# Layer 1's turned-score tiles rotate over four PSUM banks once the phase's plain scores are finished

A Trainium2 kernel in raw Bass, reviewed for correctness before it was run.

## The reference

~~~python
import numpy as np
import jax
import jax.numpy as jnp
def _softmax(x, axis=-1):
    return jax.nn.softmax(x, axis=axis)
def _gelu(x):
    return jax.nn.gelu(x, approximate=True)
def _silu(x):
    return jax.nn.silu(x)
def _sigmoid(x):
    return jax.nn.sigmoid(x)
def _layernorm(x, axis=-1, eps=1e-05):
    m = jnp.mean(x, axis=axis, keepdims=True)
    v = jnp.var(x, axis=axis, keepdims=True)
    return (x - m) / jnp.sqrt(v + eps)
def _scatter_add(tgt, idx, src, axis=0):
    return tgt.at[idx].add(src)
def _segment_sum(src, seg, n):
    return jax.ops.segment_sum(src, seg, n)
kernel_name = 'mk_cond_seq_d2_seqx_r4_638fbe'
def setup_inputs(seed: int=0):
    np.random.seed(seed)
    _w = jnp.asarray
    def _rec_inputs():
        import jax
        import jax.numpy as jnp
        _rk = jax.random.key(seed)
        x = -0.0005207 + 1.001 * jax.random.normal(jax.random.fold_in(_rk, 1), (4, 512, 256), jnp.float32)
        _lenS = 512 - jax.random.randint(jax.random.fold_in(_rk, 7), (4,), 0, max(1, 512 // 4) + 1, jnp.int32)
        _lenS2 = 512 - jax.random.randint(jax.random.fold_in(_rk, 8), (4,), 0, max(1, 512 // 4) + 1, jnp.int32)
        itok_B_34_63 = jax.random.randint(jax.random.fold_in(_rk, 12), (4,), 34, 64, jnp.int32)
        fside_Bx16xSxS_0 = -1.47943e-05 + 1.00017 * jax.random.normal(jax.random.fold_in(_rk, 13), (4, 16, 512, 512), jnp.float32)
        condB_gatescore = jax.random.uniform(jax.random.fold_in(_rk, 14), (4,), jnp.float32, 0.0, 0.581427)
        _validS = jnp.arange(512)[None, :] < _lenS[:, None]
        _validS2 = jnp.arange(512)[None, :] < _lenS2[:, None]
        _causal = jnp.tril(jnp.ones((512, 512), dtype=bool))
        mask_Bx1xSxS_bk0 = jnp.logical_not(jnp.broadcast_to(_validS[:, None, None, :], (4, 1, 512, 512)))
        return (x, itok_B_34_63, fside_Bx16xSxS_0, condB_gatescore, mask_Bx1xSxS_bk0)
    x, itok_B_34_63, fside_Bx16xSxS_0, condB_gatescore, mask_Bx1xSxS_bk0 = _rec_inputs()
    def _L0_cond_setup():
        import jax, jax.numpy as jnp
        import numpy as np
        import math
        D_MODEL = 256
        N_HEAD = 16
        HEAD_DIM = D_MODEL // N_HEAD
        D_FF = 1024
        NUM_STEPS = 100.0
        RESCALE = 4000.0
        EPS = 1e-05
        def _sin_emb(t):
            half = D_MODEL // 2
            x = t.astype(jnp.float32) / NUM_STEPS * RESCALE
            freqs = jnp.exp(jnp.arange(half, dtype=jnp.float32) * (-math.log(10000.0) / (half - 1)))
            e = x[:, None] * freqs[None, :]
            return jnp.concatenate([jnp.sin(e), jnp.cos(e)], axis=-1)
        def _ln(x):
            m = jnp.mean(x, axis=-1, keepdims=True)
            v = jnp.var(x, axis=-1, keepdims=True)
            return (x - m) / jnp.sqrt(v + EPS)
        def _gelu2(x):
            return x * jax.nn.sigmoid(1.702 * x)
        key = jax.random.key(seed)
        ks = jax.random.split(key, 24)
        B, S, D, F = (4, 128, D_MODEL, D_FF)
        std = 0.02
        inp = {'src': jax.random.normal(ks[0], (B, S, D), dtype=jnp.float32), 'src_mask': jax.random.randint(ks[1], (B, 1, S, S), 0, 2).astype(bool), 'timestep': jax.random.randint(ks[2], (B,), 0, 100, dtype=jnp.int32), 'attention_bias': jax.random.normal(ks[3], (B, N_HEAD, S, S), dtype=jnp.float32), 'W_ada': jax.random.normal(ks[4], (D, 2 * D), dtype=jnp.float32) * std, 'b_ada': jnp.zeros((2 * D,), dtype=jnp.float32), 'Wq': jax.random.normal(ks[5], (D, D), dtype=jnp.float32) * std, 'bq': jnp.zeros((D,), dtype=jnp.float32), 'Wk': jax.random.normal(ks[6], (D, D), dtype=jnp.float32) * std, 'bk': jnp.zeros((D,), dtype=jnp.float32), 'Wv': jax.random.normal(ks[7], (D, D), dtype=jnp.float32) * std, 'bv': jnp.zeros((D,), dtype=jnp.float32), 'Wo': jax.random.normal(ks[8], (D, D), dtype=jnp.float32) * std, 'bo': jnp.zeros((D,), dtype=jnp.float32), 'W1': jax.random.normal(ks[9], (D, F), dtype=jnp.float32) * std, 'b1': jnp.zeros((F,), dtype=jnp.float32), 'W2': jax.random.normal(ks[10], (F, D), dtype=jnp.float32) * std, 'b2': jnp.zeros((D,), dtype=jnp.float32), 'g2': jnp.ones((D,), dtype=jnp.float32), 'beta2': jnp.zeros((D,), dtype=jnp.float32)}
        return inp
    _L0_cond_all = _L0_cond_setup()
    _L0_cond_in = {k: v for k, v in _L0_cond_all.items() if k in ('W_ada', 'b_ada', 'Wq', 'bq', 'Wk', 'bk', 'Wv', 'bv', 'Wo', 'bo', 'W1', 'b1', 'W2', 'b2', 'g2', 'beta2')}
    del _L0_cond_all
    def _L1_cond_setup():
        import jax, jax.numpy as jnp
        import numpy as np
        D_MODEL = 256
        N_HEADS = 16
        D_HEAD = D_MODEL // N_HEADS
        D_FF = 1024
        EPS = 1e-05
        def layernorm(x, gamma, beta):
            mu = jnp.mean(x, axis=-1, keepdims=True)
            var = jnp.var(x, axis=-1, keepdims=True)
            return (x - mu) * jax.lax.rsqrt(var + EPS) * gamma + beta
        key = jax.random.key(seed)
        ks = jax.random.split(key, 16)
        B, T = (4, 512)
        s = 1.0 / np.sqrt(D_MODEL)
        sf = 1.0 / np.sqrt(D_FF)
        return {'x': jax.random.normal(ks[0], (B, T, D_MODEL), jnp.float32), 'gate_score': jax.random.uniform(ks[1], (B,), jnp.float32), 'Wq': jax.random.normal(ks[2], (D_MODEL, D_MODEL), jnp.float32) * s, 'bq': jnp.zeros((D_MODEL,), jnp.float32), 'Wk': jax.random.normal(ks[3], (D_MODEL, D_MODEL), jnp.float32) * s, 'bk': jnp.zeros((D_MODEL,), jnp.float32), 'Wv': jax.random.normal(ks[4], (D_MODEL, D_MODEL), jnp.float32) * s, 'bv': jnp.zeros((D_MODEL,), jnp.float32), 'Wo': jax.random.normal(ks[5], (D_MODEL, D_MODEL), jnp.float32) * s, 'bo': jnp.zeros((D_MODEL,), jnp.float32), 'W1': jax.random.normal(ks[6], (D_MODEL, D_FF), jnp.float32) * s, 'b1': jnp.zeros((D_FF,), jnp.float32), 'W2': jax.random.normal(ks[7], (D_FF, D_MODEL), jnp.float32) * sf, 'b2': jnp.zeros((D_MODEL,), jnp.float32), 'gamma1': jnp.ones((D_MODEL,), jnp.float32), 'beta1': jnp.zeros((D_MODEL,), jnp.float32), 'gamma2': jnp.ones((D_MODEL,), jnp.float32), 'beta2': jnp.zeros((D_MODEL,), jnp.float32)}
    _L1_cond_all = _L1_cond_setup()
    _L1_cond_in = {k: v for k, v in _L1_cond_all.items() if k in ('Wq', 'bq', 'Wk', 'bk', 'Wv', 'bv', 'Wo', 'bo', 'W1', 'b1', 'W2', 'b2', 'gamma1', 'beta1', 'gamma2', 'beta2')}
    del _L1_cond_all
    return {'x': x, 'itok_B_34_63': itok_B_34_63, 'fside_Bx16xSxS_0': fside_Bx16xSxS_0, 'condB_gatescore': condB_gatescore, 'mask_Bx1xSxS_bk0': mask_Bx1xSxS_bk0, 'L0_cond_W_ada': _L0_cond_in['W_ada'], 'L0_cond_b_ada': _L0_cond_in['b_ada'], 'L0_cond_Wq': _L0_cond_in['Wq'], 'L0_cond_bq': _L0_cond_in['bq'], 'L0_cond_Wk': _L0_cond_in['Wk'], 'L0_cond_bk': _L0_cond_in['bk'], 'L0_cond_Wv': _L0_cond_in['Wv'], 'L0_cond_bv': _L0_cond_in['bv'], 'L0_cond_Wo': _L0_cond_in['Wo'], 'L0_cond_bo': _L0_cond_in['bo'], 'L0_cond_W1': _L0_cond_in['W1'], 'L0_cond_b1': _L0_cond_in['b1'], 'L0_cond_W2': _L0_cond_in['W2'], 'L0_cond_b2': _L0_cond_in['b2'], 'L0_cond_g2': _L0_cond_in['g2'], 'L0_cond_beta2': _L0_cond_in['beta2'], 'L1_cond_Wq': _L1_cond_in['Wq'], 'L1_cond_bq': _L1_cond_in['bq'], 'L1_cond_Wk': _L1_cond_in['Wk'], 'L1_cond_bk': _L1_cond_in['bk'], 'L1_cond_Wv': _L1_cond_in['Wv'], 'L1_cond_bv': _L1_cond_in['bv'], 'L1_cond_Wo': _L1_cond_in['Wo'], 'L1_cond_bo': _L1_cond_in['bo'], 'L1_cond_W1': _L1_cond_in['W1'], 'L1_cond_b1': _L1_cond_in['b1'], 'L1_cond_W2': _L1_cond_in['W2'], 'L1_cond_b2': _L1_cond_in['b2'], 'L1_cond_gamma1': _L1_cond_in['gamma1'], 'L1_cond_beta1': _L1_cond_in['beta1'], 'L1_cond_gamma2': _L1_cond_in['gamma2'], 'L1_cond_beta2': _L1_cond_in['beta2']}
def reference(x, itok_B_34_63, fside_Bx16xSxS_0, condB_gatescore, mask_Bx1xSxS_bk0, L0_cond_W_ada, L0_cond_b_ada, L0_cond_Wq, L0_cond_bq, L0_cond_Wk, L0_cond_bk, L0_cond_Wv, L0_cond_bv, L0_cond_Wo, L0_cond_bo, L0_cond_W1, L0_cond_b1, L0_cond_W2, L0_cond_b2, L0_cond_g2, L0_cond_beta2, L1_cond_Wq, L1_cond_bq, L1_cond_Wk, L1_cond_bk, L1_cond_Wv, L1_cond_bv, L1_cond_Wo, L1_cond_bo, L1_cond_W1, L1_cond_b1, L1_cond_W2, L1_cond_b2, L1_cond_gamma1, L1_cond_beta1, L1_cond_gamma2, L1_cond_beta2):
    import jax
    import jax.numpy as jnp
    def _L0_cond_ref(src, src_mask, timestep, attention_bias, W_ada, b_ada, Wq, bq, Wk, bk, Wv, bv, Wo, bo, W1, b1, W2, b2, g2, beta2):
        import jax, jax.numpy as jnp
        import numpy as np
        import math
        D_MODEL = 256
        N_HEAD = 16
        HEAD_DIM = D_MODEL // N_HEAD
        D_FF = 1024
        NUM_STEPS = 100.0
        RESCALE = 4000.0
        EPS = 1e-05
        def _sin_emb(t):
            half = D_MODEL // 2
            x = t.astype(jnp.float32) / NUM_STEPS * RESCALE
            freqs = jnp.exp(jnp.arange(half, dtype=jnp.float32) * (-math.log(10000.0) / (half - 1)))
            e = x[:, None] * freqs[None, :]
            return jnp.concatenate([jnp.sin(e), jnp.cos(e)], axis=-1)
        def _ln(x):
            m = jnp.mean(x, axis=-1, keepdims=True)
            v = jnp.var(x, axis=-1, keepdims=True)
            return (x - m) / jnp.sqrt(v + EPS)
        def _gelu2(x):
            return x * jax.nn.sigmoid(1.702 * x)
        B, S, D = src.shape
        emb = jax.nn.silu(_sin_emb(timestep)) @ W_ada + b_ada
        scale, shift = jnp.split(emb[:, None, :], 2, axis=-1)
        x = _ln(src) * (1.0 + scale) + shift
        q = (x @ Wq + bq).reshape(B, S, N_HEAD, HEAD_DIM).transpose(0, 2, 1, 3)
        k = (x @ Wk + bk).reshape(B, S, N_HEAD, HEAD_DIM).transpose(0, 2, 1, 3)
        v = (x @ Wv + bv).reshape(B, S, N_HEAD, HEAD_DIM).transpose(0, 2, 1, 3)
        scores = jnp.einsum('bhqd,bhkd->bhqk', q / math.sqrt(HEAD_DIM), k)
        scores = scores + attention_bias
        scores = jnp.where(src_mask, -jnp.inf, scores.astype(jnp.float32))
        probs = jax.nn.softmax(scores, axis=-1).astype(v.dtype)
        ctx = jnp.einsum('bhqk,bhkd->bhqd', probs, v)
        ctx = ctx.transpose(0, 2, 1, 3).reshape(B, S, D)
        x = x + (ctx @ Wo + bo)
        h = _ln(x) * g2 + beta2
        ff = _gelu2(h @ W1 + b1) @ W2 + b2
        return x + ff
    def _L1_cond_ref(x, gate_score, Wq, bq, Wk, bk, Wv, bv, Wo, bo, W1, b1, W2, b2, gamma1, beta1, gamma2, beta2):
        import jax, jax.numpy as jnp
        import numpy as np
        D_MODEL = 256
        N_HEADS = 16
        D_HEAD = D_MODEL // N_HEADS
        D_FF = 1024
        EPS = 1e-05
        def layernorm(x, gamma, beta):
            mu = jnp.mean(x, axis=-1, keepdims=True)
            var = jnp.var(x, axis=-1, keepdims=True)
            return (x - mu) * jax.lax.rsqrt(var + EPS) * gamma + beta
        B, T, C = x.shape
        h = layernorm(x, gamma1, beta1)
        Q = (h @ Wq + bq).reshape(B, T, N_HEADS, D_HEAD).transpose(0, 2, 1, 3)
        K = (h @ Wk + bk).reshape(B, T, N_HEADS, D_HEAD).transpose(0, 2, 1, 3)
        V = (h @ Wv + bv).reshape(B, T, N_HEADS, D_HEAD).transpose(0, 2, 1, 3)
        scores = jnp.einsum('bhqd,bhkd->bhqk', Q, K) / np.sqrt(D_HEAD)
        causal = jnp.tril(jnp.ones((T, T), dtype=bool))
        scores = jnp.where(causal, scores, -jnp.inf)
        attn = jax.nn.softmax(scores, axis=-1)
        ctx = jnp.einsum('bhqk,bhkd->bhqd', attn, V)
        ctx = ctx.transpose(0, 2, 1, 3).reshape(B, T, C)
        attn_out = ctx @ Wo + bo
        x1 = x + attn_out
        h2 = layernorm(x1, gamma2, beta2)
        ff = jax.nn.gelu(h2 @ W1 + b1, approximate=False) @ W2 + b2
        x2 = x1 + ff
        g = gate_score[:, None, None]
        return x + g * (x2 - x)
    x = _L0_cond_ref(x, mask_Bx1xSxS_bk0, itok_B_34_63, fside_Bx16xSxS_0, L0_cond_W_ada, L0_cond_b_ada, L0_cond_Wq, L0_cond_bq, L0_cond_Wk, L0_cond_bk, L0_cond_Wv, L0_cond_bv, L0_cond_Wo, L0_cond_bo, L0_cond_W1, L0_cond_b1, L0_cond_W2, L0_cond_b2, L0_cond_g2, L0_cond_beta2)
    x = _L1_cond_ref(x, condB_gatescore, L1_cond_Wq, L1_cond_bq, L1_cond_Wk, L1_cond_bk, L1_cond_Wv, L1_cond_bv, L1_cond_Wo, L1_cond_bo, L1_cond_W1, L1_cond_b1, L1_cond_W2, L1_cond_b2, L1_cond_gamma1, L1_cond_beta1, L1_cond_gamma2, L1_cond_beta2)
    return x
_drawn_inputs = setup_inputs
def setup_inputs(seed=0):
    import zlib
    import numpy as np
    out = dict(_drawn_inputs(seed))
    spreads = {'L0_cond_b_ada': (0.0, 0.1),
     'L0_cond_bq': (0.0, 0.8),
     'L0_cond_bk': (0.0, 2.0),
     'L0_cond_bv': (0.0, 0.275),
     'L0_cond_bo': (0.0, 0.1),
     'L0_cond_b1': (0.0, 0.1),
     'L0_cond_b2': (0.0, 0.1),
     'L0_cond_g2': (1.0, 0.6),
     'L0_cond_beta2': (0.0, 0.768),
     'L1_cond_bq': (0.0, 0.8),
     'L1_cond_bk': (0.0, 2.0),
     'L1_cond_bv': (0.0, 0.355),
     'L1_cond_bo': (0.0, 0.383),
     'L1_cond_b1': (0.0, 0.648),
     'L1_cond_b2': (0.0, 0.462),
     'L1_cond_gamma1': (1.0, 0.6),
     'L1_cond_beta1': (0.0, 0.334),
     'L1_cond_gamma2': (1.0, 0.58),
     'L1_cond_beta2': (0.0, 0.63)}
    factors = {'fside_Bx16xSxS_0': 8.0, 'L0_cond_Wq': 8.0, 'L0_cond_Wk': 8.0, 'L0_cond_Wv': 3.067}
    for name, (base, spread) in spreads.items():
        noise = np.random.default_rng([zlib.crc32(name.encode()), seed]).standard_normal(out[name].shape)
        drawn = base * np.exp(spread * noise) if base else spread * noise
        out[name] = jnp.asarray(drawn.astype(out[name].dtype))
    for name, factor in factors.items():
        out[name] = (out[name] * factor).astype(out[name].dtype)
    return out
~~~

## The kernel before

This version passed the check below.

Parts that the change does not touch are left out, as marked.

~~~python
import math
from collections import namedtuple
from contextlib import ExitStack
import numpy as np
import concourse.bass as bass
from concourse import mybir
F32 = mybir.dt.float32
BF16 = mybir.dt.bfloat16
U8 = mybir.dt.uint8
I32 = mybir.dt.int32
ALU = mybir.AluOpType
ACT = mybir.ActivationFunctionType
AX_X = mybir.AxisListType.X
P = 128
B, S, D = 4, 512, 256
H, DH, F = 16, 16, 1024
T = S // P
C = D // P
FC = F // P
G = 4
NG = H // G
QW = 32
PARTS = 3
VW = DH + 1
Q_ROLE = [0, 0, 1, 0, 2, 1]
K_ROLE = [0, 1, 0, 2, 0, 1]
ROLES = len(Q_ROLE)
ROWS = DH * ROLES
SHIFT = ROWS + PARTS
QSCALE = DH ** -0.5
EPS = 1e-5
BIG = 1e37
GELU_K = 1.702
NUM_STEPS, RESCALE = 100.0, 4000.0
ROUND = 12582912.0
TWO_PI_HI, TWO_PI_MID = 6.28125, 0.0019350051879882812
TWO_PI_LO = float(2 * np.pi - TWO_PI_HI - TWO_PI_MID)
PI_IN = 3.1415925
ATT = [(0, 0), (0, 1), (1, 0), (0, 2), (1, 1), (0, 3), (1, 2), (1, 3)]
STEPS = H * T
CHUNKS = 3
E_TILES = {0: STEPS, 1: H * CHUNKS}
PV_TILES = {0: 2 * H, 1: H}
RING = 12
AHEAD = 3
MASK_AHEAD = 6
LAG = 8
Y_SLOTS = 4 * (H + LAG)
KEEP = 6
VALUES_AT = 2
P1_AT = {0: 0, 3: 512, 1: 640, 2: 1024}
P1 = 1280
CHUNK_TILES = [(0,), (3, 1), (2,)]
LAST = 10 ** 6
NORMS = [(0, 0, 0), (0, 1, 0), (0, 0, 1), (1, 0, 0), (0, 1, 1), (0, 2, 0), (1, 0, 1), (1, 1, 0), (0, 2, 1), (0, 3, 0),
         (1, 1, 1), (1, 2, 0), (0, 3, 1), (1, 3, 0), (1, 2, 1), (1, 3, 1)]
Plan = namedtuple("Plan", "tail turn out late ln2 t2 ffn f1 step f2 per early g1 g_step g2 g_per pre ln ada t1 qk qk_by v",
                  defaults=(None,) * 23)
PLANS = {
    ("start", 0): Plan(pre=(0, 0), ln=0, ada=0, t1=2, qk=4, qk_by=2, v=(12, 14)),
    ("X", -1): Plan(pre=(0, 1), ln=2, ada=6, t1=12, qk=14, qk_by=2),
    ("X", 0): Plan(tail=(0, 0), turn=5, out=(9, 10), late=(0, 1, (3, 4)), ln2=13, t2=19,
                   ffn=(0, 0), f1=(20, 21, 23, 24, 26, 27, 29, 30), step=0, f2=(33, 40), per=2.5,
                   pre=(1, 0), ln=48, t1=54, qk=56, qk_by=2, v=(64, 66)),
    ("Y", 0): Plan(tail=(0, 1), turn=5, out=(9, 10), ln2=13, t2=20,
                   pre=(0, 2), ln=22, ada=22, t1=30, qk=33, qk_by=3, v=(46, 48)),
    ("X", 1): Plan(tail=(1, 0), turn=4, out=(9, 12), ln2=15, t2=28,
                   ffn=(0, 1), f1=(1, 3, 5, 7, 10, 13, 15, 17), step=1, f2=(19, 29), per=2,
                   pre=(1, 1), ln=38, t1=44, qk=46, qk_by=2, v=(54, 56)),
    ("Y", 1): Plan(tail=(0, 2), turn=5, out=(9, 12), ln2=15, t2=32,
                   ffn=(1, 0), f1=(1, 3, 5, 7, 10, 13, 15, 17), step=1, f2=(20, 33), per=1.5,
                   pre=(0, 3), ln=22, ada=19, t1=45, qk=49, qk_by=4, v=(66, 70)),
    ("X", 2): Plan(tail=(1, 1), turn=4, out=(9, 12), ln2=15, t2=28,
                   ffn=(0, 2), f1=(1, 3, 5, 7, 10, 13, 15, 17), step=1, f2=(19, 29), per=2,
                   pre=(1, 2), ln=38, t1=44, qk=46, qk_by=2, v=(54, 56)),
    ("Y", 2): Plan(tail=(0, 3), turn=5, out=(9, 12), ln2=15, t2=28,
                   ffn=(1, 1), f1=(1, 3, 5, 7, 10, 13, 15, 17), step=1, f2=(19, 29), per=2,
                   early=(0, 3), g1=(38, 40, 41, 43, 44, 46, 47, 49), g_step=0, g2=(52, 59), g_per=2.5,
                   pre=(1, 3), ln=67, t1=73, qk=75, qk_by=2),
    ("Y", 3): Plan(tail=(1, 2), turn=5, out=(9, 10), late=(1, 3, (3, 4)), ln2=13, t2=19,
                   ffn=(1, 2), f1=(20, 21, 23, 24, 26, 27, 29, 30), step=0, f2=(33, 48), per=1.2),
    ("end", 3): Plan(tail=(1, 3), turn=1, out=(5, 6), ln2=9, t2=15,
                     ffn=(1, 3), f1=(17, 18, 19, 20, 21, 22, 23, 24), step=0, f2=(30, 40), per=2),
}
def bank_starts():
    for at in PLANS.values():
        starts = []
        if at.late:
            starts += [(at.late[2][i], 0, (*at.late[:2], "V", i, "v")) for i in range(2)]
        if at.tail:
            starts += [(at.out[i], 0, (*at.tail, "O", i, "v")) for i in range(2)]
# ... lines 92 to 108 left out
PHASES = [key for key in PLANS if key[0] in "XY"]
BANKS = list(bank_starts())
BANK_NO = {key[:4]: n for n, key in enumerate(BANKS)}
def second_slot(at, start, n, per):
    kind = next(key[0] for key in PLANS if PLANS[key] is at)
    room = [s for s in range(start, start + 40) if kind != "X" or s >= STEPS or s % (2 * G) != VALUES_AT]
    return room[int(n / per)]
def place(l, b):
    return ATT.index((l, b))
def s_no(l, b, i):
    return STEPS * place(l, b) + i
def e_no(l, b, i):
    return sum(E_TILES[k] for k, _ in ATT[:place(l, b)]) + i
def pv_no(l, b, i):
# ... lines 123 to 130 left out
def masked_by_vector(b, s):
    return b == 0 and s % 4 == 1
def masks(b, s, vector):
    return sum(masked_by_vector(c, i) == vector for c in range(b + 1) for i in range(s + 1 if c == b else STEPS))
# ... lines 135 to 145 left out
def w_loads(n):
    return sum(i == 0 or ATT[i][0] != ATT[i - 1][0] for i in range(n + 1))
class Stream:
    def __init__(self, work):
        self.work = work
        self.due = next(work, None)
    def upto(self, slot):
        while self.due is not None and self.due <= slot:
            self.due = next(self.work, None)
def all_upto(streams, slot):
# ... lines 156 to 161 left out
def two_layers(nc, a, out):
# ... lines 163 to 170 left out
    VECTORS = [(0, "bq", C), (0, "bk", C), (1, "bq", C), (1, "bk", C), (0, "b1", FC), (0, "g2", C), (0, "beta2", C),
               (1, "b1", FC), (1, "gamma2", C), (1, "beta2", C), (1, "gamma1", C), (1, "beta1", C)]
    N_COLS = sum(n for _, _, n in VECTORS)
    ROW_AT = {v[:2]: sum(n for _, _, n in VECTORS[:i]) for i, v in enumerate(VECTORS)}
    N_SWAPPED = 4 * C
    COL_AT = {v: at + (N_COLS if v[1] in ("bq", "bk") else 0) for v, at in ROW_AT.items()}
    GAMMA2 = ["g2", "gamma2"]
    with ExitStack() as ctx:
        def sb(name, shape, dt=F32):
            return ctx.enter_context(nc.sbuf_tensor(name, shape, dt))
        def ps(name, shape, dt=F32):
            return ctx.enter_context(nc.psum_tensor(name, shape, dt))
        def sem(name):
            return ctx.enter_context(nc.semaphore(name))
# ... lines 185 to 205 left out
        mv = sb("mv", [P, T, 2])
        var_eps, rstd, neg_half = (sb(n, [P, T]) for n in ("var_eps", "rstd", "neg_half"))
        craw = sb("craw", [P, S])
        ctxn = sb("ctxn", [P, T, P])
        ctxd = sb("ctxd", [P, C, S])
        inv_sum = sb("inv_sum", [P, T, G])
        q6 = sb("q6", [P, H, S], BF16)
        k6 = sb("k6", [P, H, S], BF16)
        vx = [sb(f"vx{l}", [P, T, VW * H + QW - VW]) for l in range(2)]
        tiles = sb("tiles", [P, RING, S])
        rmax = [sb(f"rmax{l}", [P, STEPS]) for l in range(2)]
        rneg = sb("rneg", [P, 2, G * T])
        mparts = sb("mparts", [P, 2, PARTS, G * T], BF16)
        mT = sb("mT", [PARTS * G * T, 2, P], BF16)
        prob = sb("prob", [P, G * T * S + 256])
        work = sb("work", [P, 4096])
        mask_u8 = sb("mask_u8", [P, T, S], U8)
        junk = sb("junk", [P, 2, S], BF16)
        prob0 = prob[:, 0:G * T * S].rearrange("p (x g k q) -> p x g k q", x=2, g=G, k=T)
        prob1 = prob[:, 0:KEEP * P1].rearrange("p (s n) -> p s n", n=P1)
        gT = work[:, :].rearrange("p (f n) -> p f n", f=FC)
        rem = work[:, 0:1024].rearrange("p (x n) -> p x n", x=2)
        part = work[:, 1024:4096].bitcast(BF16).rearrange("p (c x w n) -> p c x w n", c=C, x=2, w=PARTS)
        raw = [res[B - 1 - l][:, :, :].rearrange("p (x c) d -> p x c d", x=2) for l in range(2)]
        wada = prob[:, 0:1024].rearrange("p (c n) -> p c n", c=C)
        bada = prob[0:B, 1024:1536]
        emb = prob[:, 1536:1600].rearrange("p (i x b) -> p i x b", i=8, x=2)
        vec = prob[0:N_COLS, 1664:1792]
        swapped = prob[0:N_SWAPPED, 1792:1920]
        psS = ps("psS", [P, 2, S])
        psE = ps("psE", [P, 2, S])
        psC = ps("psC", [P, S])
        psM = ps("psM", [P, S])
        psD = ps("psD", [P, 2, S])
        def col(l, name, i):
            at = COL_AT[l, name] + i
            return cols[:, at:at + 1]
        def tile(b, s):
            return tiles[:, (b * STEPS + s) % RING, :]
        ada_in, vec_in, rows_in, made, embed, embed_act = (sem(n) for n in (
            "ada_in", "vec_in", "rows_in", "made", "embed", "embed_act"))
        step_in, ones_set, turned_vec = sem("step_in"), sem("ones_set"), sem("turned_vec")
        ada_filled, ada_ready, ada4_ready, cols_filled, cols_ready, small_ready = (sem(n) for n in (
            "ada_filled", "ada_ready", "ada4_ready", "cols_filled", "cols_ready", "small_ready"))
        qk_in, w_in, wo_in = ([sem(f"{n}{l}") for l in range(2)] for n in ("qk_in", "w_in", "wo_in"))
        w1_in, w2_in, wq_scaled = sem("w1_in"), sem("w2_in"), sem("wq_scaled")
        x_in, mask_in, mask_ready = [sem(f"x_in{b}") for b in range(B)], sem("mask_in"), sem("mask_ready")
        tile_in = [sem(f"tile_in{i}") for i in range(RING)]
        masked_p, masked_v, shifted_a, shifted_v = (sem(n) for n in ("masked_p", "masked_v", "shifted_a", "shifted_v"))
        s_filled, s_drained, e_filled, e_done = (sem(n) for n in ("s_filled", "s_drained", "e_filled", "e_done"))
        pv_done, raw_ready, raw_turned, ctx_normed, ctx_turned, ctx_ready = (sem(n) for n in (
            "pv_done", "raw_ready", "raw_turned", "ctx_normed", "ctx_turned", "ctx_ready"))
        mparts_ready, m_filled, m_drained, m_rows = (sem(n) for n in ("mparts_ready", "m_filled", "m_drained", "m_rows"))
        d_filled, drained_a, drained_v = (sem(n) for n in ("d_filled", "drained_a", "drained_v"))
        high_ready, parts_ready, sig_ready = sem("high_ready"), sem("parts_ready"), sem("sig_ready")
        roles_in = [sem(f"roles_in{c}") for c in range(C)]
        diagonal_done = sem("diagonal_done")
        v_step, stats_ready, rstd_ready, norm_ready = (sem(n) for n in ("v_step", "stats_ready", "rstd_ready", "norm_ready"))
        bo_added, b2_added, x1_set, x1_sub, x1_b2 = (sem(n) for n in ("bo_added", "b2_added", "x1_set", "x1_sub", "x1_b2"))
        y_ready, y_out = sem("y_ready"), sem("y_out")
        N_ADA, N_VEC, N_ROWS = 16 * 2, 16 * len(VECTORS), 16 * 7
        N_MADE, N_EMBED, N_SMALL = 7, 15, 3
        N_ROLES = 16 * 2 * ROLES
        def wait_bank(eng, l, b, kind, i):
            eng.wait_ge(d_filled, BANK_NO[l, b, kind, i] + 1)
        def wait_emptied(eng, l, b, kind, i):
            n = BANK_NO[l, b, kind, i]
            eng.wait_ge(drained_a if BANKS[n][4] == "a" else drained_v, emptied(n))
        def wait_shifted(eng, b, s):
            eng.wait_ge(shifted_v if shifted_by_vector(s) else shifted_a, shifts(b, s))
        block = ctx.enter_context(nc.Block())
        @block.sync
        def _(sp):
            def load_tile(n):
                if n >= RING:
                    sp.wait_ge(e_filled, e_no(0, (n - RING) // STEPS, (n - RING) % STEPS) + 1)
                h, t = tile_of(n % STEPS)
                sp.dma_start(tiles[:, n % RING, :], bias_dram[n // STEPS * H + h, t]).then_inc(tile_in[n % RING], 16)
# ... lines 284 to 289 left out
            def load_w1(n):
                if n >= len(ATT) or (n and ATT[n][0] == ATT[n - 1][0]):
                    return
                if n:
                    wait_bank(sp, *ATT[n - 1], "F1", FC - 1)
                sp.dma_start(w1[:, :, :], par[ATT[n][0]]["W1"].rearrange("(c p) n -> p c n", p=P)).then_inc(w1_in, 16)
            def load_w2(n):
                if n >= len(ATT) or (n and ATT[n][0] == ATT[n - 1][0]):
                    return
                if n:
                    wait_bank(sp, *ATT[n - 1], "F2", 1)
                sp.dma_start(w2[:, :, :], par[ATT[n][0]]["W2"].rearrange("(c p) n -> p c n", p=P)).then_inc(w2_in, 16)
            def to_roles(l, b, c):
                sp.wait_ge(parts_ready, 4 * place(l, b) + 2 * c + 2)
                if place(l, b):
                    pl, pb = ATT[place(l, b) - 1]
                    if pl:
                        sp.wait_ge(e_filled, e_no(1, pb, CHUNKS * H // C * (c + 1)))
                    else:
                        sp.wait_ge(s_filled, s_no(0, pb, STEPS // C * (c + 1)))
                for x, (dst, roles) in enumerate(((q6, Q_ROLE), (k6, K_ROLE))):
                    for r, w in enumerate(roles):
                        sp.dma_start(dst[r:ROWS:ROLES, c * H // C:(c + 1) * H // C, :], part[:, c, x, w, :]).then_inc(roles_in[c], 16)
            def max_rows(b, g):
                sp.wait_ge(m_drained, b * NG + g + 1)
                for w in range(PARTS):
                    sp.dma_start(q6[ROWS + w:ROWS + w + 1, g * G:(g + 1) * G, :], mT[w * G * T:(w + 1) * G * T, g % 2, :]).then_inc(m_rows, 16)
            def store(b):
                sp.wait_ge(y_ready, 2 * (b + 1))
# ... lines 319 to 417 left out
        def _(pool):
# ... lines 419 to 465 left out
            def diagonal(b, h):
                pool.wait_ge(e_done, e_no(1, b, CHUNKS * (h + 1)))
                at = h % KEEP * P1
                for blocks in (prob[:, at:at + 2048].rearrange("p (i n) -> p i n", i=2)[:, :, 0:P],
                               prob[:, at + 512:at + 768].rearrange("p (i n) -> p i n", i=2)):
# ... lines 471 to 502 left out
            pool.wait_ge(bo_added, 1)
            pool.memset(k6[ROWS:SHIFT, :, :], 1.0).then_inc(ones_set, 1)
            pool.wait_ge(ones_set, 3)
            swap_columns(1)
            for kind, b in PHASES:
# ... lines 508 to 517 left out
                else:
                    for slot in range(Y_SLOTS):
                        u, i = divmod(slot, 4)
                        if u >= LAG and i == 3:
                            diagonal(b, u - LAG)
                        all_upto(dense, slot)
                    the_rest(dense, Y_SLOTS)
                    set_x1(b)
                    if b + 2 < B:
                        for s in range(MASK_AHEAD):
                            add_mask(b + 2, s)
            dense = streams(PLANS["end", B - 1])
            the_rest(dense, 0)
        @block.scalar
        def _(act):
            act.wait_ge(embed, N_EMBED)
            act.activation(emb[:, 4, :, :], emb[:, 3, :, :], ACT.Sin).then_inc(embed_act, 1)
            act.wait_ge(embed_act, 1)
            act.activation(emb[:, 5, :, :], emb[:, 4, :, :], ACT.Exp, scale=-1.0).then_inc(embed_act, 1)
            def from_max(b, s):
                if shifted_by_vector(s):
                    return
                act.wait_ge(s_drained, s_no(0, b, s) + 1)
                act.activation(tile(b, s), tile(b, s), ACT.Identity, scale=-1.0, bias=rmax[0][:, s:s + 1]).then_inc(shifted_a, 1)
            def exp0(b, s):
                part_no, j = s // (2 * G), s % (2 * G) // 2
                if s % (2 * G) == 0:
                    same = part_no >= 2 or b == 1
                    act.wait_ge(pv_done, pv_no(0, b, T * (part_no - 1)) if same else pv_no(0, b, 0))
                act.wait_ge(e_filled, e_no(0, b, s) + 1)
                act.activation(prob0[:, part_no % 2, j, :, s % 2 * P:(s % 2 + 1) * P],
                               psE[:, e_no(0, b, s) % 2, :].rearrange("p (k q) -> p k q", k=T), ACT.Exp, scale=-1.0).then_inc(e_done, 1)
            def exp1(b, h, p):
                if h < KEEP:
                    act.wait_ge(pv_done, pv_no(1, b, 0))
                else:
                    act.wait_ge(pv_done, pv_no(1, b, T * ((h - KEEP) // G + 1)))
                n = e_no(1, b, CHUNKS * h + p)
                act.wait_ge(e_filled, n + 1)
                lo = P1_AT[CHUNK_TILES[p][0]]
                hi = P1_AT[CHUNK_TILES[p][-1]] + S - CHUNK_TILES[p][-1] * P
                act.activation(prob1[:, h % KEEP, lo:hi], psE[:, n % 2, 0:hi - lo], ACT.Exp).then_inc(e_done, 1)
            def keep_context(l, b, g):
                act.wait_ge(pv_done, pv_no(l, b, PV_TILES[l] // NG * (g + 1)))
                if group_no(l, b, g):
                    act.wait_ge(raw_turned, group_no(l, b, g))
                act.activation(craw[:, :], psC[:, :], ACT.Copy).then_inc(raw_ready, 1)
            def keep_channels(l, b, c):
                act.wait_ge(ctx_turned, C * place(l, b) + c + 1)
                if place(l, b):
                    wait_bank(act, *ATT[place(l, b) - 1], "O", 1)
                act.activation(ctxd[:, c, :], psM[:, :], ACT.Copy).then_inc(ctx_ready, 1)
            def max_out(b, g):
                act.wait_ge(m_filled, b * NG + g + 1)
                if b * NG + g >= 2:
                    act.wait_ge(m_rows, 16 * PARTS * (b * NG + g - 1))
                act.activation(mT[:, g % 2, :], psM[:, :].bitcast(BF16)[0:PARTS * G * T, 0:P], ACT.Copy).then_inc(m_drained, 1)
            def keep_turned(l, b, kind):
                for c in range(C):
                    n = BANK_NO[l, b, kind, c]
                    wait_bank(act, l, b, kind, c)
                    if kind == "T2":
                        scale, shift = col(l, GAMMA2[l], c), col(l, "beta2", c)
                    elif l:
                        scale, shift = col(l, "gamma1", c), col(l, "beta1", c)
                    else:
                        scale, shift = 1.0, 0.0
                    dst = hT2 if kind == "T2" else hT
                    act.activation(dst[:, c, :], psD[:, n % 2, :], ACT.Identity, scale=scale, bias=shift).then_inc(drained_a, 1)
            def keep_ada(b):
                n = BANK_NO[0, b, "ada", 0]
                wait_bank(act, 0, b, "ada", 0)
                if b:
                    act.wait_ge(norm_ready, T * (NORMS.index((0, b - 1, 0)) + 1))
                act.activation(ada[:, :], psD[:, n % 2, :], ACT.Copy).then_inc(drained_a, 1)
            def keep_high(l, b, i):
                c, x = divmod(i, 2)
                n = BANK_NO[l, b, "QK", i]
                act.wait_ge(roles_in[c], N_ROLES * place(l, b))
# ... lines 597 to 646 left out
            def phase_x(b, dense):
                for s in range(AHEAD - 1):
                    from_max(b + 1, s)
                for s in range(STEPS):
# ... lines 651 to 653 left out
                    g = s // (4 * G) - 1
                    if g >= 0 and s % (4 * G) == 5:
                        keep_context(0, b + 1, g)
                    if s == 2 * 4 * G + 11:
# ... lines 658 to 660 left out
            def phase_y(b, dense):
                for slot in range(Y_SLOTS):
                    u, i = divmod(slot, 4)
                    if u >= LAG and i < CHUNKS:
                        exp1(b, u - LAG, i)
                    if i == 0 and u % G == 1 and G < u <= H + 1:
                        max_out(b, u // G - 1)
                    if i == 0 and u >= LAG + G and (u - LAG) % G == 1 and (u - LAG) // G - 1 < NG - 1:
                        keep_context(1, b, (u - LAG) // G - 1)
                    if slot == 4 * (LAG + 2 * G + 3):
                        keep_channels(1, b, 0)
                    all_upto(dense, slot)
# ... lines 673 to 686 left out
        def _(pe):
# ... lines 688 to 702 left out
            def transposed(l, b, kind):
# ... lines 704 to 706 left out
                for t in range(T):
                    pe.wait_ge(norm_ready, T * NORMS.index((l, b, int(which))) + t + 1)
                    for c in range(C):
                        mm = pe.transpose(dst[c][:, t * P:(t + 1) * P], src[:, t, c * P:(c + 1) * P], ident[:, :])
                        if t == T - 1:
                            mm.then_inc(d_filled, 1)
            def ada_rows(b):
                dst = bank(0, b, "ada", 0)
                pe.matmul(dst, ident[0:B, b:b + 1].to_broadcast([B, P]), ada4[:, :], start=True, stop=True).then_inc(d_filled, 1)
            def project_qk(l, b, i):
                n, x = divmod(i, 2)
                dst = bank(l, b, "QK", i)
                for c in range(C):
                    if i == 0:
                        wait_emptied(pe, l, b, "T1", c)
                    mm = pe.matmul(dst, (wk if x else wq)[l][:, c, n * P:(n + 1) * P], hT[:, c, :], start=c == 0, stop=c == C - 1)
                mm.then_inc(d_filled, 1)
            def project_v(l, b, i):
                dst = bank(l, b, "V", i)
                for t in (2 * i, 2 * i + 1):
                    for c in range(C):
                        mm = pe.matmul(dst[:, t % 2 * D:(t % 2 + 1) * D], hT[:, c, t * P:(t + 1) * P], wv[l][:, c, :],
                                       start=c == 0, stop=c == C - 1)
                mm.then_inc(d_filled, 1)
            def output(l, b, i):
                dst = bank(l, b, "O", i)
                pe.wait_ge(ctx_ready, C * place(l, b) + C)
                for t in (2 * i, 2 * i + 1):
                    for c in range(C):
                        mm = pe.matmul(dst[:, t % 2 * D:(t % 2 + 1) * D], ctxd[:, c, t * P:(t + 1) * P], wo[l][:, c, :],
                                       start=c == 0, stop=c == C - 1)
                mm.then_inc(d_filled, 1)
            def inner(l, b, f, c):
                if f == 0 and c == 0:
                    pe.wait_ge(w1_in, 16 * w_loads(place(l, b)))
                if c == 0:
                    bank(l, b, "F1", f)
                if f == 0:
                    wait_emptied(pe, l, b, "T2", c)
                n = BANK_NO[l, b, "F1", f]
                mm = pe.matmul(psD[:, n % 2, :], w1[:, c, f * P:(f + 1) * P], hT2[:, c, :], start=c == 0, stop=c == C - 1)
                if c == C - 1:
                    mm.then_inc(d_filled, 1)
            def outer(l, b, t, f):
                n = BANK_NO[l, b, "F2", t // 2]
                if t == 0 and f == 0:
                    pe.wait_ge(w2_in, 16 * w_loads(place(l, b)))
                if t % 2 == 0 and f == 0:
                    bank(l, b, "F2", t // 2)
                if t == 0:
                    wait_emptied(pe, l, b, "F1", f)
                mm = pe.matmul(psD[:, n % 2, t % 2 * D:(t % 2 + 1) * D], gT[:, f, t * P:(t + 1) * P], w2[:, f, :],
                               start=f == 0, stop=f == FC - 1)
                if t % 2 and f == FC - 1:
                    mm.then_inc(d_filled, 1)
            def scores0(b, s):
                h, t = tile_of(s)
                n = s_no(0, b, s)
                if s % (STEPS // C) == 0:
                    pe.wait_ge(roles_in[s * C // STEPS], N_ROLES * (place(0, b) + 1))
                if n >= 2:
                    pe.wait_ge(s_drained, n - 1)
                pe.matmul(psS[:, n % 2, :], q6[0:ROWS, h, t * P:(t + 1) * P], k6[0:ROWS, h, :], start=True, stop=True).then_inc(s_filled, 1)
            def turn(b, s):
                n = e_no(0, b, s)
                if n >= 2:
                    pe.wait_ge(e_done, n - 1)
                wait_shifted(pe, b, s)
                for kt in range(T):
                    mm = pe.transpose(psE[:, n % 2, kt * P:(kt + 1) * P], tile(b, s)[:, kt * P:(kt + 1) * P], ident[:, :])
                mm.then_inc(e_filled, 1)
            def values0(b, part_no):
                g, half = divmod(part_no, 2)
                pe.wait_ge(e_done, e_no(0, b, 2 * G * (part_no + 1)))
                if part_no == 0:
                    wait_emptied(pe, 0, b, "V", 1)
                if half == 0:
                    pe.wait_ge(raw_ready, group_no(0, b, g))
                for kt in range(T):
                    for j in range(G):
                        at = VW * (g * G + j)
                        mm = pe.matmul(psC[j * QW:(j + 1) * QW, half * S // 2:(half + 1) * S // 2], vx[0][:, kt, at:at + QW],
                                       prob0[:, part_no % 2, j, kt, :], start=kt == 0, stop=kt == T - 1)
                    mm.then_inc(pv_done, 1)
            def scores1(b, h, t):
                n = s_no(1, b, h * T + t)
                if t == 0 and h % (H // C) == 0:
                    pe.wait_ge(roles_in[h * C // H], N_ROLES * (place(1, b) + 1))
                pe.wait_ge(s_drained, n - 1)
                pe.matmul(psS[:, n % 2, 0:(t + 1) * P], q6[0:ROWS, h, t * P:(t + 1) * P], k6[0:ROWS, h, 0:(t + 1) * P],
                          start=True, stop=True).then_inc(s_filled, 1)
            def turned_scores(b, h, p):
                n = e_no(1, b, CHUNKS * h + p)
                if h % G == 0 and p == 0:
                    pe.wait_ge(m_rows, 16 * PARTS * (b * NG + h // G + 1))
                pe.wait_ge(e_done, n - 1)
                for kt in CHUNK_TILES[p]:
                    lo, w = P1_AT[kt] - P1_AT[CHUNK_TILES[p][0]], S - kt * P
                    mm = pe.matmul(psE[:, n % 2, lo:lo + w], k6[0:SHIFT, h, kt * P:(kt + 1) * P], q6[0:SHIFT, h, kt * P:S],
                                   start=True, stop=True)
                mm.then_inc(e_filled, 1)
            def values1(b, g):
                pe.wait_ge(diagonal_done, 2 * (H * b + G * (g + 1)))
                if g == 0:
                    wait_emptied(pe, 1, b, "V", 1)
                pe.wait_ge(raw_ready, group_no(1, b, g))
                for kt in range(T):
                    for j in range(G):
                        h = g * G + j
                        mm = pe.matmul(psC[j * QW:(j + 1) * QW, kt * P:S], vx[1][:, kt, VW * h:VW * h + QW],
                                       prob1[:, h % KEEP, P1_AT[kt]:P1_AT[kt] + S - kt * P], start=kt == 0, stop=kt == T - 1)
                    mm.then_inc(pv_done, 1)
            def turn_context(l, b, g):
                n = group_no(l, b, g)
                dst = m_bank(ctx_normed, n + 1)
                pe.wait_ge(raw_ready, n + 1)
                for t in range(T):
                    mm = pe.transpose(dst[:, t * P:(t + 1) * P], craw[:, t * P:(t + 1) * P], ident[:, :])
                mm.then_inc(raw_turned, 1)
            def turn_channels(l, b, c):
                n = C * place(l, b) + c
                dst = m_bank(ctx_ready, n + 1)
                pe.wait_ge(ctx_normed, group_no(l, b, 2 * c + 1) + 1)
                for t in range(T):
                    mm = pe.transpose(dst[:, t * P:(t + 1) * P], ctxn[:, t, :], ident[:, :])
                mm.then_inc(ctx_turned, 1)
            def turn_max(b, g):
                dst = m_bank(m_drained, b * NG + g + 1)
                pe.wait_ge(mparts_ready, b * NG + g + 1)
                pe.transpose(dst.bitcast(BF16)[0:PARTS * G * T, 0:P], mparts[:, g % 2, :, :].rearrange("p w r -> p (w r)"), ident_b[:, :])\
                    .then_inc(m_filled, 1)
            def tail(at):
                if not at.tail:
                    return
                l, b = at.tail
                if l:
# ... lines 843 to 893 left out
            def phase_x(b, dense):
                for s in range(AHEAD):
                    scores0(b + 1, s)
                for s in range(STEPS):
# ... lines 898 to 900 left out
                    part_no = s // (2 * G) - 1
                    if part_no >= 0 and s % (2 * G) == VALUES_AT:
                        values0(b + 1, part_no)
                    if s >= 4 * G and s % (4 * G) == 7:
                        turn_context(0, b + 1, s // (4 * G) - 1)
                    if s == 2 * 4 * G + 10:
# ... lines 907 to 909 left out
            def phase_y(b, dense):
                for slot in range(Y_SLOTS):
                    u, i = divmod(slot, 4)
                    if u < H:
                        scores1(b, u, i)
                    if u >= LAG and i < CHUNKS:
                        turned_scores(b, u - LAG, i)
                    if i == 0 and u % G == 1 and G < u <= H + 1:
                        turn_max(b, u // G - 1)
                    if i == 3 and u >= LAG + G and (u - LAG) % G == 0:
                        values1(b, (u - LAG) // G - 1)
                    if i == 1 and u >= LAG + G and (u - LAG) % G == 2 and (u - LAG) // G - 1 < NG - 1:
                        turn_context(1, b, (u - LAG) // G - 1)
                    if slot == 4 * (LAG + 2 * G + 3) - 1:
                        turn_channels(1, b, 0)
                    all_upto(dense, slot)
# ... lines 926 to 928 left out
            for c in range(C):
                mm = pe.matmul(psM[0:B, :], emb[:, 7, c, :], wada[:, c, :], start=c == 0, stop=c == C - 1)
            mm.then_inc(ada_filled, 1)
            pe.wait_ge(made, N_MADE)
            pe.wait_ge(turned_vec, 1)
            pe.transpose(psS[:, 0, 0:N_COLS], vec[:, :], ident[0:N_COLS, 0:N_COLS])
            pe.transpose(psS[:, 0, N_COLS:N_COLS + N_SWAPPED], swapped[:, :], ident[0:N_SWAPPED, 0:N_SWAPPED]).then_inc(cols_filled, 1)
            pe.wait_ge(ada4_ready, 2)
            ada_rows(0)
# ... lines 938 to 961 left out
        def _(dve):
# ... lines 963 to 1020 left out
            dve.wait_ge(cols_filled, 1)
            dve.tensor_copy(cols[:, :], psS[:, 0, 0:N_COLS + N_SWAPPED]).then_inc(cols_ready, 1)
            dve.wait_ge(cols_ready, 1)
            for l in range(2):
# ... lines 1025 to 1125 left out
            def add_bias(b, s):
                n = s_no(0, b, s)
                if masked_by_vector(b, s):
                    dve.wait_ge(masked_v, masks(b, s, True))
                else:
                    dve.wait_ge(masked_p, masks(b, s, False))
                dve.wait_ge(s_filled, n + 1)
                dve.tensor_tensor_reduce(tile(b, s), psS[:, n % 2, :], tile(b, s), 1.0, -3e38, ALU.add, ALU.max,
                                         rmax[0][:, s:s + 1]).then_inc(s_drained, 1)
            def from_max(b, s):
                if not shifted_by_vector(s):
                    return
                dve.wait_ge(s_drained, s_no(0, b, s) + 1)
                dve.tensor_scalar(tile(b, s), tile(b, s), rmax[0][:, s:s + 1], -1.0, ALU.subtract, ALU.mult).then_inc(shifted_v, 1)
            def find_max(b, h, t):
                n = s_no(1, b, h * T + t)
                w = (t + 1) * P
                dve.wait_ge(s_filled, n + 1)
                if h or t >= 2:
                    dve.wait_ge(s_drained, n - 1)
                dve.tensor_tensor_reduce(junk[:, n % 2, 0:w], psS[:, n % 2, 0:w], later[:, S - w:S], 1.0, -3e38, ALU.add, ALU.max,
                                         rmax[1][:, h * T + t:h * T + t + 1]).then_inc(s_drained, 1)
            def split_max(b, g):
                m = rmax[1][:, g * G * T:(g + 1) * G * T]
                high, middle, low = (mparts[:, g % 2, w, :] for w in range(PARTS))
                left = rneg[:, g % 2, :]
                dve.wait_ge(s_drained, s_no(1, b, G * T * (g + 1)))
                if b * NG + g >= 2:
                    dve.wait_ge(m_filled, b * NG + g - 1)
# ... lines 1155 to 1161 left out
            def divide_by_sums(l, b, g):
                rows = psM[:, :].rearrange("p (t j e) -> p t j e", t=T, e=QW)
                dve.wait_ge(raw_turned, group_no(l, b, g) + 1)
                if g % 2 == 0 and group_no(l, b, g):
                    dve.wait_ge(ctx_turned, group_no(l, b, g) // 2)
                last = mark(dve.reciprocal(inv_sum[:, :, :], rows[:, :, :, DH]))
# ... lines 1168 to 1236 left out
            def phase_x(b, dense):
                for s in range(-AHEAD, STEPS):
                    if 0 <= s + AHEAD < STEPS:
                        if s < 0 and masked_by_vector(b + 1, s + AHEAD):
                            add_mask(b + 1, s + AHEAD)
                        add_bias(b + 1, s + AHEAD)
                    if 0 <= s + AHEAD - 1 < STEPS:
                        from_max(b + 1, s + AHEAD - 1)
                    if s >= 0 and s + AHEAD + 1 < STEPS and masked_by_vector(b + 1, s + AHEAD + 1):
                        add_mask(b + 1, s + AHEAD + 1)
                    if s >= 4 * G and s % (4 * G) == 8:
                        divide_by_sums(0, b + 1, s // (4 * G) - 1)
                    if s >= 0:
                        all_upto(dense, s)
                the_rest(dense, STEPS)
            def phase_y(b, dense):
                for slot in range(Y_SLOTS):
                    u, i = divmod(slot, 4)
                    if u < H:
                        find_max(b, u, i)
                    if i == 0 and u % G == 0 and G <= u <= H:
                        split_max(b, u // G - 1)
                    if i == 2 and u >= LAG + G and (u - LAG) % G == 2 and (u - LAG) // G - 1 < NG - 1:
                        divide_by_sums(1, b, (u - LAG) // G - 1)
                    all_upto(dense, slot)
                the_rest(dense, Y_SLOTS)
# ... lines 1263 to 1281 left out
_NAMES = ("x itok_B_34_63 fside_Bx16xSxS_0 condB_gatescore mask_Bx1xSxS_bk0 "
# ... lines 1283 to 1286 left out
def kernel(**inputs):
# ... lines 1288 to 1293 left out
    for name in _NAMES:
        v = _np.ascontiguousarray(inputs[name])
        arrays[f"in_{name}"] = v
        args[name] = nc.dram_tensor(f"in_{name}", v.shape, _mybir.dt.from_np(v.dtype), kind="ExternalInput").ap()
    out = nc.dram_tensor("out", (B, S, D), F32, kind="ExternalOutput").ap()
# ... lines 1299 to 1302 left out
~~~

## The change

In a layer-1 phase the two `psS` banks fall idle after the last head's `scores1`, while turned scores and their exponentials still have `FREED = LAG * CHUNKS` = 24 of 48 tiles to go. The change lends `psS` to those tiles through `e_bank`, so they cycle over two `psE` and two `psS` banks. TensorE can then run four tiles ahead of ScalarE's `exp1` instead of two. The waits in `turned_scores` are widened to match, and `scores0` waits until the borrowed banks have been read before it takes them back.

~~~diff
--- before.py
+++ after.py
@@ -50,8 +50,9 @@
 VALUES_AT = 2
 P1_AT = {0: 0, 3: 512, 1: 640, 2: 1024}
 P1 = 1280
 CHUNK_TILES = [(0,), (3, 1), (2,)]
+FREED = LAG * CHUNKS
 LAST = 10 ** 6
 NORMS = [(0, 0, 0), (0, 1, 0), (0, 0, 1), (1, 0, 0), (0, 1, 1), (0, 2, 0), (1, 0, 1), (1, 1, 0), (0, 2, 1), (0, 3, 0),
          (1, 1, 1), (1, 2, 0), (0, 3, 1), (1, 3, 0), (1, 2, 1), (1, 3, 1)]
 Plan = namedtuple("Plan", "tail turn out late ln2 t2 ffn f1 step f2 per early g1 g_step g2 g_per pre ln ada t1 qk qk_by v",
@@ -239,8 +240,11 @@
         psD = ps("psD", [P, 2, S])
         def col(l, name, i):
             at = COL_AT[l, name] + i
             return cols[:, at:at + 1]
+        def e_bank(n, k):
+            k -= FREED
+            return psE[:, n % 2, :] if k < 0 or k % 4 < 2 else psS[:, k % 4 - 2, :]
         def tile(b, s):
             return tiles[:, (b * STEPS + s) % RING, :]
         ada_in, vec_in, rows_in, made, embed, embed_act = (sem(n) for n in (
             "ada_in", "vec_in", "rows_in", "made", "embed", "embed_act"))
@@ -555,9 +559,9 @@
                 n = e_no(1, b, CHUNKS * h + p)
                 act.wait_ge(e_filled, n + 1)
                 lo = P1_AT[CHUNK_TILES[p][0]]
                 hi = P1_AT[CHUNK_TILES[p][-1]] + S - CHUNK_TILES[p][-1] * P
-                act.activation(prob1[:, h % KEEP, lo:hi], psE[:, n % 2, 0:hi - lo], ACT.Exp).then_inc(e_done, 1)
+                act.activation(prob1[:, h % KEEP, lo:hi], e_bank(n, CHUNKS * h + p)[:, 0:hi - lo], ACT.Exp).then_inc(e_done, 1)
             def keep_context(l, b, g):
                 act.wait_ge(pv_done, pv_no(l, b, PV_TILES[l] // NG * (g + 1)))
                 if group_no(l, b, g):
                     act.wait_ge(raw_turned, group_no(l, b, g))
@@ -765,8 +769,10 @@
                 if s % (STEPS // C) == 0:
                     pe.wait_ge(roles_in[s * C // STEPS], N_ROLES * (place(0, b) + 1))
                 if n >= 2:
                     pe.wait_ge(s_drained, n - 1)
+                if b and s < 2:
+                    pe.wait_ge(e_done, e_no(0, b, 0) - 1 + s)
                 pe.matmul(psS[:, n % 2, :], q6[0:ROWS, h, t * P:(t + 1) * P], k6[0:ROWS, h, :], start=True, stop=True).then_inc(s_filled, 1)
             def turn(b, s):
                 n = e_no(0, b, s)
                 if n >= 2:
@@ -798,12 +804,18 @@
             def turned_scores(b, h, p):
                 n = e_no(1, b, CHUNKS * h + p)
                 if h % G == 0 and p == 0:
                     pe.wait_ge(m_rows, 16 * PARTS * (b * NG + h // G + 1))
-                pe.wait_ge(e_done, n - 1)
+                k = CHUNKS * h + p - FREED
+                if k < 4:
+                    pe.wait_ge(e_done, n - 1 if k < 2 else n - k)
+                else:
+                    pe.wait_ge(e_done, n - 3)
+                if k == 2:
+                    pe.wait_ge(s_drained, s_no(1, b, STEPS))
                 for kt in CHUNK_TILES[p]:
                     lo, w = P1_AT[kt] - P1_AT[CHUNK_TILES[p][0]], S - kt * P
-                    mm = pe.matmul(psE[:, n % 2, lo:lo + w], k6[0:SHIFT, h, kt * P:(kt + 1) * P], q6[0:SHIFT, h, kt * P:S],
+                    mm = pe.matmul(e_bank(n, CHUNKS * h + p)[:, lo:lo + w], k6[0:SHIFT, h, kt * P:(kt + 1) * P], q6[0:SHIFT, h, kt * P:S],
                                    start=True, stop=True)
                 mm.then_inc(e_filled, 1)
             def values1(b, g):
                 pe.wait_ge(diagonal_done, 2 * (H * b + G * (g + 1)))
~~~

## The check

The check is the build for the chip, then a run in the instruction-level simulator with its race detector on. The run must end, and the outputs must be finite and agree with the reference within bounds. The ways it can end:

A. it passes
B. a data race: two accesses to the same memory (SBUF, PSUM or DRAM) that nothing orders, a PSUM bank conflict among them
C. a semaphore race: a wait that different increments can meet, or an increment or clear that is not ordered with a wait and can change what the wait sees
D. deadlock or hang: instructions wait on each other for ever, whether the build finds the cycle, the simulator stops, or the run times out
E. NaN or inf turns up in an output or on the way
F. wrong values: finite, but they differ from the reference by more than the check allows
G. a read of memory that was never written or still holds another tile's data, or an access out of bounds
H. the build refuses the kernel: no space, an operand or instruction that the hardware rules do not allow, or a check of the builder such as low-precision accumulation
I. the chip stops the program with an error

## The review, before the run

**Bank choice.** `E_TILES` are 64 and 48, so `n % 2` equals the parity of the tile index. With k counted from tile 24, k = 0, 1 use `psE[0]`, `psE[1]`, and k = 2, 3 use `psS[0]`, `psS[1]`. The cycle has period four. Tiles 44, 45, 46, 47 (k = 20..23) land in psE0, psE1, psS0, psS1. Writer and reader both call `e_bank(n, CHUNKS * h + p)`, so they agree.

**Reuse inside the phase.**
- For k < 2 the wait `n - 1` covers tile n-2, the last user of that bank.
- For k >= 4 the wait `n - 3` covers tile n-4, the last user of the same bank.
- For k = 2, 3 the previous reader is VectorE's `find_max`. `pe.wait_ge(s_drained, s_no(1, b, STEPS))` at k = 2 waits for all 64, and k = 3 follows on the same queue. Safe.
- No cycle arises. `scores1` and `find_max` end at slot 63, and k = 2 comes at slot 66.

**Shapes.** Chunk widths are 512, 512 and 256 fp32, each within one bank. Each matmul is its own start/stop group on its own columns, as before. Safe.

**Return of psS to layer 0.** After a Y phase, `scores0(b, 0)` waits for `e_no(0, b, 0) - 1`, which covers tile 46 in psS0. `scores0(b, 1)` waits for one more, which covers tile 47 in psS1. Both match the parity of `s_no`. For b = 1 the wait is unneeded but satisfiable, because `exp0` of the previous batch does not depend on the new scores. `turn` waits `n - 1`, which more than covers psE's last users, tiles 44 and 45.

**Return of psS to layer 1.** `PHASES` ends X2, Y2, Y3, and `ATT` ends `(1, 2), (1, 3)`. After Y2 the next user of `psS` is therefore `scores1(3, 0, 0)`, not `scores0`. `scores1` is unchanged.
- Its n is 64·7 = 448, so it writes `psS[0]`, where tile 46 of batch 2 was placed.
- `pe.wait_ge(s_drained, n - 1)` asks for 447. Y2's `find_max` brought the count to 448 before k = 2, so it says nothing about `exp1`.
- `roles_in[0]` depends on `parts_ready` and on `e_filled` reaching 24 tiles of the previous phase. Neither implies that tile 46 was exponentiated.
- The last `e_done` wait on TensorE is tile 47's, `n - 3`, which proves only tiles up to 43. Y2's dense TensorE work is planned to end near slot 81 and adds nothing.

So tiles 44 to 47 may all be waiting for ScalarE when TensorE reaches Y3. Before the change this was harmless, because `psS` never held exponential input.

**What could still order it.** `values1(2, 3)` in Y3's `tail` waits on `diagonal_done`, and Pool's `diagonal` waits on `e_done` for head 15. That would order everything if it precedes `scores1(3, 0, 0)`. The body of `tail` is left out. `Stream.__init__` runs a generator to its first yield, so an unyielded `values1` would run before the phase.

If it first yields slot 0, it runs in `all_upto(dense, 0)`, after slot 0's `scores1`. The new wait in `scores0` is needed only in that second case, since X1 and X2 carry the same kind of tail. This points to the second case. Then `scores1(3, 0, 0)` overwrites `psS[0]` unordered with `exp1(2, 15, 1)`, while `scores1(3, 0, 1)` is ordered by the intervening `values1`.

The Trainium skill's PSUM page says the chip does not arbitrate two engines in one bank and quadrant, so a semaphore must order them.

**Other checks.** `e_done` has one in-order producer, so threshold waits are unambiguous. `prob1` reuse is still guarded by `pv_done`. The `to_roles` refills of `q6`/`k6` behind a layer-1 attention wait on `e_filled`, and running further ahead does not weaken that. Arithmetic is unchanged.

**Least trust:** `scores1` at the Y2 to Y3 boundary.

A 0.25, B 0.67, C 0.01, D 0.03, E 0.01, F 0.02, G 0.005, H 0.005, I 0.00

Forecast: B

## The result

The version failed with a data race.

~~~text
PsumBankConflict: PSUM bank conflict (core 0): PE WRITE(psS) and the earlier Activation READ(psS) both use PSUM bank 0, partitions 0-31, and nothing orders them: the earlier instruction is Activation instruction #789 and engine PE is only synchronized with Activation instructions through #786. Two engines may not access one 2048-byte PSUM bank within the same 32-partition quadrant at the same time, reads included and whether or not their bytes overlap (here partitions 0-127 on Activation and 0-127 on PE): the bank is one single-ported RAM per partition and the hardware does not arbitrate. On trn2 the NEFF runs to completion and NRT reports TRAINIUM_NC_ERROR_TYPE_PSUM_COLLISION (NRT_EXEC_COMPLETED_WITH_ERR, code 1004), a colliding read can return corrupted data and a colliding Activation or DVE write is mostly dropped; measured for every pairing of a PE write, an Activation read or write and a DVE read or write in one block, clean across quadrants and across banks. Order the two with a semaphore wait, or put them on different banks. (neuron-cc's scheduler fences such pairs, in a pass concourse does not run; Tile serializes the accesses to each PSUM bank.)
Prior Instruction I-3546 : ACT Activation wait:S[e_filled]>=399 out=[dt.float32@prob_set+4352:[[8448, 128], [1, 512]]] in=[dt.float32@psS_set:[[1024, 128], [1, 512]], 0, 1, 0] func=ActivationFunctionType.Exp  update:S[e_done]++1
Current Instruction I-8509 :  PE Matmult wait:S[s_drained]>=447 out=[dt.float32@psS_set:[[1024, 128], [1, 128]]] in=[dt.bfloat16@k6_set:[[8192, 96], [1, 128]], dt.bfloat16@q6_set:[[8192, 96], [1, 128]]] start_tensor_calc=True stop_tensor_calc=True tile_size=(128, 128) tile_position=(0, 0)  update:S[s_filled]++1
~~~

## The repair

A later version passed the same check. Against the failing version:

~~~diff
--- before.py
+++ after.py
@@ -793,18 +793,20 @@
                         at = VW * (g * G + j)
                         mm = pe.matmul(psC[j * QW:(j + 1) * QW, half * S // 2:(half + 1) * S // 2], vx[0][:, kt, at:at + QW],
                                        prob0[:, part_no % 2, j, kt, :], start=kt == 0, stop=kt == T - 1)
                     mm.then_inc(pv_done, 1)
             def scores1(b, h, t):
                 n = s_no(1, b, h * T + t)
                 if t == 0 and h % (H // C) == 0:
                     pe.wait_ge(roles_in[h * C // H], N_ROLES * (place(1, b) + 1))
                 pe.wait_ge(s_drained, n - 1)
+                if b == B - 1 and h == 0 and t < 2:
+                    pe.wait_ge(e_done, e_no(1, b, 0) - 1 + t)
                 pe.matmul(psS[:, n % 2, 0:(t + 1) * P], q6[0:ROWS, h, t * P:(t + 1) * P], k6[0:ROWS, h, 0:(t + 1) * P],
                           start=True, stop=True).then_inc(s_filled, 1)
             def turned_scores(b, h, p):
                 n = e_no(1, b, CHUNKS * h + p)
                 if h % G == 0 and p == 0:
                     pe.wait_ge(m_rows, 16 * PARTS * (b * NG + h // G + 1))
                 k = CHUNKS * h + p - FREED
                 if k < 4:
                     pe.wait_ge(e_done, n - 1 if k < 2 else n - k)
~~~

## Why

**What the change did to psS.** Before it, `psS` in a layer-1 phase had one writer, TensorE's plain scores, and one reader, VectorE. `s_drained` counted every read. The change gives `psS` a second reader: `e_bank` places tiles with k % 4 of 2 or 3 there, and ScalarE's `exp1` reads them, counted in `e_done`. The next writer of each `psS` bank then needs an `e_done` wait as well, unless something else orders it.

`scores0` got one (`pe.wait_ge(e_done, e_no(0, b, 0) - 1 + s)`). `scores1` did not. In `PLANS`, and so in `PHASES`, ("Y", 3) directly follows ("Y", 2). At that boundary the next writer of `psS` is `scores1`.

**The arithmetic of the message.**
- The six `ATT` entries before (1, 2) give 64+64+48+64+48+64 = 352 tiles. The ScalarE instruction waits `e_filled` >= 399, so n = 398 and the tile is 46 of batch 2, which is head 15, p = 1.
- k = 46 - 24 = 22, and 22 % 4 = 2, so `e_bank` returns `psS[:, 0, :]`.
- The output offset agrees: 15 % 6 = 3, and 3·1280 + 512 = 4352, the `prob_set+4352` in the message.
- The TensorE instruction waits `s_drained` >= 447 and writes 128 columns. So n = 448 = 64·7, which is `scores1(3, 0, 0)` into `psS[0]`.

**Why nothing orders them.** TensorE's last `e_done` wait in batch 2's turned scores is tile 47's, n = 399, which asks for 396 and proves tiles up to 43. Tiles 44 to 47 may still be unread.

`scores1(3, 0, 0)` then waits for `s_drained` >= 447. The k = 2 wait in `turned_scores` had already required 448, so this adds nothing. `roles_in[0]` rests on `e_filled` and `parts_ready`, and the run shows that neither carries tile 46's read.

The tool says TensorE is synchronised through ScalarE instruction #786 and the read is #789. That distance fits tiles 43 and 46 with no other ScalarE instruction between them. The printed `phase_y` shows none there, but the dense stream is partly left out.

The bytes overlap too: the write covers columns 0–127 of the 512 being read.

**The repair.** It adds one conditional wait in `scores1`: `pe.wait_ge(e_done, e_no(1, b, 0) - 1 + t)`, under `b == B - 1 and h == 0 and t < 2`. For b = 3, `e_no(1, 3, 0)` is 400.
- t = 0 waits for 399, which includes tile 46, the last reader of `psS[0]`.
- t = 1 waits for 400, which includes tile 47, the last reader of `psS[1]`.

Later scores follow on the same queue. `b == B - 1` suffices, because before Y0 nothing has been lent, and Y1 and Y2 each follow an X phase, whose `scores0` has already taken `psS` back.

This cures the fault: it waits on the increment that the reader itself makes on completion. It closes no cycle. `exp1` for head 15 needs value products only through group 2, which are issued inside Y2, and the repaired version passed.

The bank choice, the `exp1` operand, the waits in `turned_scores` and the guard in `scores0` are the same in the passing version. They are not at fault.

**Not settled.** The body of `tail` is left out. The run shows that nothing orders `exp1` of tile 46 before slot 0's `scores1`. Whether `values1(2, 3)` would have ordered t = 1, making the second half of the guard redundant, is not run.

## On a chip

Yes, if TensorE reaches `scores1(3, 0, 0)` before ScalarE has finished reading tile 46. By the PSUM page of the Trainium skill, a TensorE write against a ScalarE read in one bank and quadrant at the same time raises a collision error (status 1004) and the read can return wrong data; here the write also lands on columns 0–127 of the tile, so where those are not yet read head 15 of batch 2 would get wrong probabilities, even without a collision. No chip run is shown, but the code lets TensorE go on with up to four exponentials outstanding.

## The review in hindsight

The review forecast B and named the accesses the tool reported: `scores1(3, 0, 0)` against `exp1(2, 15, 1)` in `psS[0]`, with the wait at 447.

The deciding step was to list the next writer of the borrowed banks for every phase boundary, not only the one the change guards: "After Y2 the next user of `psS` is therefore `scores1(3, 0, 0)`, not `scores0`." It then took the waits it could see before that write and asked of each whether it implied the read of tile 46. The last one, "which proves only tiles up to 43", fits the tool's #786 against #789.

The remaining doubt was whether the left-out `tail` ran `values1` before the phase. The review argued from the presence of a guard in `scores0` that it did not, and the run agrees. Its further remark that `scores1(3, 0, 1)` "is ordered by the intervening `values1`" rests on the same left-out lines. The run does not test it, and the repair guards t = 1 anyway.

## What to carry to other kernels

When a buffer or PSUM bank is lent to a second reader, list every instruction that can be its next writer, across all phase orders including the last ones, and check that each is ordered, by its own wait or an earlier one on its queue, behind the last read of that bank: by a count of the new reader's semaphore that covers it, unless something else orders it. An old drain semaphore counts only the old reader, so its wait can be met while the new reader is still in flight. Widening a reuse window from two tiles to four also weakens what the producer's last wait proves at the end of the phase: work out which tiles may still be unread there.
